# A change to a kernel

A Trainium2 kernel in raw Bass. Each change is traced through the code before it is run; then its result is given, and at the end why.

## The inputs

From the reference program:

~~~python
kernel_name = 'mk_prb_d2_jaxref_r4_83c490'
~~~

The reference program's inputs, by name, type and shape:

~~~text
L0_attn_x: float32 [32, 512, 256]
L0_attn_Wqkv: float32 [768, 256]
L0_attn_bqkv: float32 [768]
L0_attn_Wout: float32 [256, 256]
L0_attn_bout: float32 [256]
L0_ffn_weight: float32 [256, 256]
L0_ffn_aux_weight1: float32 [256, 256]
L0_ffn_aux_weight2: float32 [256, 256]
L0_ffn_bias: float32 [256]
L1_attn_W_x: float32 [256, 96]
L1_attn_W_dt: float32 [64, 256]
L1_attn_b_dt: float32 [256]
L1_attn_A_log: float32 [256, 16]
L1_attn_D: float32 [256]
L1_attn_W_out: float32 [256, 256]
L1_attn_b_out: float32 [256]
L1_ffn_enc_w: float32 [256, 512]
L1_ffn_enc_b: float32 [512]
L1_ffn_s2c_w: float32 [512, 64]
L1_ffn_s2c_b: float32 [64]
L1_ffn_r_w1: float32 [64, 64]
L1_ffn_r_b1: float32 [64]
L1_ffn_r_w2: float32 [64, 8]
L1_ffn_r_b2: float32 [8]
L1_ffn_e_w1: float32 [8, 64, 256]
L1_ffn_e_b1: float32 [8, 256]
L1_ffn_e_w2: float32 [8, 256, 64]
L1_ffn_e_b2: float32 [8, 64]
L1_ffn_c2s_w: float32 [64, 512]
L1_ffn_c2s_b: float32 [512]
L1_ffn_dec_w: float32 [512, 256]
L1_ffn_dec_b: float32 [256]
L1_ffn_ln_g: float32 [256]
L1_ffn_ln_b: float32 [256]
~~~

## The kernel

This version passes the check below. Parts that the changes do not touch are left out, as marked.

~~~python
from contextlib import ExitStack
import concourse.bass as bass
from concourse import mybir
def layered_kernel(nc, x_in, w, out):
    F32 = mybir.dt.float32
    BF16 = mybir.dt.bfloat16
    ALU = mybir.AluOpType
    ACT = mybir.ActivationFunctionType
    AX = mybir.AxisListType
    B, L, D = x_in.shape
    P = 128
    T = L // P
    KC = D // P
    H, WINDOW = 16, 64
    DH = D // H
    HH = P // DH
    G = 4
    KW = P + WINDOW
    NEG = -1e30
    N_STATES = w["L1_attn_A_log"].shape[1]
    RANK = w["L1_attn_W_dt"].shape[0]
    XD = RANK + 2 * N_STATES
    HID = w["L1_ffn_enc_w"].shape[1]
    MH = HID // P
    E, MD, EH = w["L1_ffn_e_w1"].shape
    EK = EH // P
    Q = 4
    NQ = N_STATES // Q
    LN_EPS = 1e-5
    SCAN_EPS = 1e-12
    UNITS = [(hf, a, t) for hf in range(KC) for a in range(HH // G) for t in range(T)]
    SCANS = [(c, q) for c in range(T) for q in range(NQ)]
    NU, NS = len(UNITS), len(SCANS)
    ctx = ExitStack()
    with ctx:
        def sb(name, shape, dt=F32):
            return ctx.enter_context(nc.sbuf_tensor(name, shape, dt))
        ident = sb("ident", [P, P])
        ident16 = sb("ident16", [P, P], BF16)
        ones = sb("ones", [P, P])
        ones16 = sb("ones16", [P, P], BF16)
        upto = sb("upto", [P, P])
        after = sb("after", [P, P])
# ... lines 44 to 64 left out
        decay = sb("decay", [P, N_STATES, D])
# ... lines 66 to 78 left out
        qT = sb("qT", [P, KC, L])
        kT = sb("kT", [P, KC, WINDOW + L])
        vh = sb("vh", [P, T, H, 2 * DH])
        th = sb("th", [P, T, D])
        pr = [sb(f"pr{i}", [P, G, 2 * P]) for i in range(2)]
        prT = [sb(f"prT{i}", [P, G, 2, P]) for i in range(2)]
        aT = sb("aT", [P, KC, L])
        x1 = sb("x1", [P, T, D])
        big = sb("big", [P, 8 * 1024])
        qm = big[:, :].rearrange("p (h l) -> p h l", h=HH * KC)
        tmp = [big[:, 1024 * i:1024 * (i + 1)].rearrange("p (q d) -> p q d", q=Q) for i in range(8)]
        e_t, ee_t, f_t, x_t = tmp[0:2], tmp[2:4], tmp[4:6], tmp[6:8]
        stat = sb("stat", [P, T, 6])
        mv = sb("mv", [P, T, 2])
        rstd = sb("rstd", [P, T])
# ... lines 94 to 97 left out
        bc = sb("bc", [P, T, 2 * N_STATES])
        z = sb("z", [P, T, D])
        az = sb("az", [P, T, D])
        delta, gg = az, z
        dsum = sb("dsum", [P, 2, D])
        tail = sb("tail", [P, T, D])
        fsum = sb("fsum", [P, NQ, Q * D])
        ysum = sb("ysum", [P, T, D])
# ... lines 106 to 117 left out
        ps = [ctx.enter_context(nc.psum_tensor(f"ps{i}", [P, 1024], F32)) for i in range(4)]
        s_slot = [(2, 0, 1)[u % 3] for u in range(NU)]
        W_LOADS = 76
        C_ALL = 33
        WT_ALL = 82
        PER = {}
        def sem(name, per):
            s = ctx.enter_context(nc.semaphore(name))
            PER[id(s)] = per
            return s
# ... lines 128 to 131 left out
        wt = sem("wt", 0)
        x_in_s = sem("x_loaded", 16)
        stored = sem("stored", 16)
        passed = sem("passed", 0)
# ... lines 136 to 139 left out
        xn_s = [sem(f"xnorm{i}", T) for i in range(2)]
# ... lines 141 to 149 left out
        th_s = sem("th", 1)
# ... lines 151 to 167 left out
        bc_s = sem("bc", 1)
# ... lines 169 to 175 left out
        yu = sem("yu", 1)
        tail_ps = sem("tail_ps", 1)
        tail_s = sem("tail", 1)
        et = sem("et", NS)
        ee1 = sem("e", NS)
        ee2 = sem("e_eps", NS)
        f_s = sem("f", NS * Q)
        rc_s = sem("rc", NS)
        sc_ps = sem("scan_ps", NS)
        xx = sem("xx", NS * Q)
        fs = sem("fsum", NQ * (T - 1))
        ya = sem("yadd", NS * 3)
        yT_ps = sem("yT_ps", 1)
        yT_s = sem("yT", 1)
        y1_ps = sem("y1_ps", 1)
# ... lines 191 to 215 left out
        x_v = x_in.rearrange("b (t p) d -> b p t d", p=P)
# ... lines 217 to 227 left out
        nsel = big[0:N_STATES, 20 * D:20 * D + N_STATES * P].rearrange("p (n m) -> p n m", n=N_STATES)
        br = fsum[:, :, :].rearrange("p a b -> p (a b)")[:, 0:7 * 512].rearrange("p (k c) -> p k c", k=7)
        ROWS = (0, 32, 64)
        @block.sync
        def _(sp):
            def col(v):
                return v.rearrange("(m p) -> p m", p=P)
            def row(v):
                return v.rearrange("(a n) -> a n", a=1)
            sp.wait_ge(const, 7)
            loads = [
                (wqkv_n, w["L0_attn_Wqkv"].rearrange("(m p) c -> p m c", p=P)),
# ... lines 240 to 277 left out
            with nc.allow_non_contiguous_dma("small vectors, once"):
                for dst, src in loads:
                    sp.dma_start(dst, src).then_inc(w_in, 16)
            assert len(loads) == W_LOADS
            sp.sem_inc(stored, 16)
            sp.dma_start(xb[:, :, :], x_v[0]).then_inc(x_in_s, 16)
            with sp.Fori(0, B - 1) as it:
                def n(s, k):
                    return it * PER[id(s)] + k
                nxt = x_v[bass.ds(it + 1, 1)].rearrange("o p t d -> p (o t) d")
                dst = o_v[bass.ds(it, 1)].rearrange("o p t d -> p (o t) d")
                sp.wait_ge(xn_s[0], n(xn_s[0], T))
                sp.wait_ge(xth, n(xth, 1))
                sp.dma_start(xb[:, :, :], nxt).then_inc(x_in_s, 16)
                sp.wait_ge(out_s, n(out_s, T))
                sp.dma_start(dst, ob[:, :, :]).then_inc(stored, 16)
            sp.wait_ge(out_s, B * T)
            sp.dma_start(o_v[B - 1], ob[:, :, :]).then_inc(stored, 16)
            sp.wait_ge(stored, 16 * (B + 1))
        @block.gpsimd
        def _(pool):
            def keep(t, pattern, base, mult, fill, last=const):
                pool.affine_select(out=t, in_=t, compare_op=ALU.is_ge, fill=fill, base=base,
                                   pattern=pattern, channel_multiplier=mult).then_inc(cdone, 1)
            for t in (wr1[:, :], we1[:, :, :], wc2s[:, :], br, kT[:, :, :], vh[:, :, :, :], ob[:, 0:2, :]):
                pool.memset(t, 0.0).then_inc(const, 1)
# ... lines 304 to 328 left out
            keep(mask0[:, :, :], [[0, 2], [1, KW]], -WINDOW, 0, NEG)
            pool.wait_ge(w_in, 16 * W_LOADS)
            pool.wait_ge(wt, WT_ALL)
            with pool.Fori(0, B) as it:
                def n(s, k):
                    return it * PER[id(s)] + k
                def norm(i, eps):
                    pool.wait_ge(aggr[i], n(aggr[i], T))
                    pool.tensor_tensor(rstd[:, :], mv[:, :, 1], eps[:, :], ALU.add).then_inc(var[i], 1)
                    pool.wait_ge(var[i], n(var[i], 1))
                    pool.tensor_tensor(rstd[:, :], rstd[:, :], mhalf[:, :], ALU.pow).then_inc(rstd_s[i], 1)
                norm(0, eps1)
                for hf in range(KC):
                    for a in range(HH // G):
                        pool.wait_ge(q_s, n(q_s, hf + 1))
                        pool.tensor_tensor(qm[:, hf * HH + a * G:hf * HH + (a + 1) * G, :],
                                           qT[:, hf:hf + 1, :].to_broadcast([P, G, L]),
                                           headsel[:, a * G:(a + 1) * G].unsqueeze(2).to_broadcast([P, G, L]),
                                           ALU.mult).then_inc(qm_s, 1)
                for u, (hf, a, t) in enumerate(UNITS):
                    pool.wait_ge(prc_s, n(prc_s, u + 1))
                    p = pr[u % 2][:, :, WINDOW:2 * P]
                    pool.tensor_tensor(p, p, prc[:, u % 2, :].unsqueeze(2).to_broadcast([P, G, KW]),
                                       ALU.mult).then_inc(pn, 1)
                pool.wait_ge(th_s, n(th_s, 1))
                pool.tensor_tensor(x1[:, :, :], xb[:, :, :], th[:, :, :], ALU.add).then_inc(xth, 1)
                norm(1, eps1)
                pool.wait_ge(xn_s[1], n(xn_s[1], T))
                pool.tensor_tensor(ysum[:, :, :], xn2[:, :, :], d_all[:, :].unsqueeze(1).to_broadcast([P, T, D]),
                                   ALU.mult).then_inc(yu, 1)
                pool.wait_ge(delta_s, n(delta_s, 1))
                pool.tensor_tensor(dsum[:, 1, :], delta[:, 2, :], delta[:, 3, :], ALU.add).then_inc(dsum_s, 1)
                pool.wait_ge(dsum_s, n(dsum_s, 1))
                pool.tensor_tensor(dsum[:, 0, :], delta[:, 1, :], dsum[:, 1, :], ALU.add).then_inc(dsum_s, 1)
                pool.tensor_tensor(gg[:, :, :], delta[:, :, :], xn2[:, :, :], ALU.mult).then_inc(g_s, 1)
                for v, (c, q) in enumerate(SCANS):
                    if c < T - 1:
                        pool.wait_ge(f_s, n(f_s, Q * (v + 1)))
                        f = f_t[v % 2].rearrange("p q d -> p (q d)")
                        if c == 0:
                            pool.sem_inc(passed, 1)
                            pool.tensor_copy(fsum[:, q, :], f).then_inc(fs, 1)
                        else:
                            pool.wait_ge(sc_ps, n(sc_ps, v + 1))
                            pool.tensor_tensor(fsum[:, q, :], fsum[:, q, :], f, ALU.add).then_inc(fs, 1)
                    X = x_t[v % 2]
                    pool.wait_ge(xx, n(xx, Q * (v + 1)))
                    pool.tensor_tensor(X[:, 0:2, :], X[:, 0:2, :], X[:, 2:4, :], ALU.add).then_inc(ya, 1)
                    pool.wait_ge(ya, n(ya, 3 * v + 1))
                    pool.tensor_tensor(X[:, 0, :], X[:, 0, :], X[:, 1, :], ALU.add).then_inc(ya, 1)
                    pool.wait_ge(ya, n(ya, 3 * v + 2))
                    pool.tensor_tensor(ysum[:, c, :], ysum[:, c, :], X[:, 0, :], ALU.add).then_inc(ya, 1)
                norm(2, eps4)
        @block.scalar
        def _(act):
            act.wait_ge(w_in, 16 * W_LOADS)
            act.activation(aexp, alog, ACT.Exp).then_inc(wt, 1)
            act.mul(benc[:, :], benc[:, :], 0.5).then_inc(wt, 1)
            act.mul(bc2s[:, :], bc2s[:, :], 0.5).then_inc(wt, 1)
            act.mul(bqk[:, 0, :], bqk[:, 0, :], DH ** -0.5).then_inc(wt, 1)
            act.wait_ge(wt, WT_ALL)
            with act.Fori(0, B) as it:
                def n(s, k):
                    return it * PER[id(s)] + k
                act.wait_ge(xnT_ps[0], n(xnT_ps[0], 1))
                act.activation(xnT[:, :, :].rearrange("p k l -> p (k l)"), ps[0][:, :], ACT.Copy).then_inc(xnT_s[0], 1)
                for hf in range(KC):
                    act.wait_ge(q_ps, n(q_ps, 1))
                    act.activation(qT[:, hf, :], ps[1][:, hf * L:(hf + 1) * L], ACT.Identity, bias=bqk[:, 0, hf:hf + 1],
                                   scale=DH ** -0.5).then_inc(q_s, 1)
                for hf in range(KC):
                    act.wait_ge(k_ps, n(k_ps, 1))
                    act.activation(kT[:, hf, WINDOW:WINDOW + L], ps[2][:, hf * L:(hf + 1) * L], ACT.Identity,
                                   bias=bqk[:, 1, hf:hf + 1]).then_inc(k_s, 1)
                act.wait_ge(h_ps, n(h_ps, 1))
                act.activation(th[:, :, :].rearrange("p t d -> p (t d)"), ps[1][:, :], ACT.Tanh).then_inc(th_s, 1)
                for u, (hf, a, t) in enumerate(UNITS):
                    act.wait_ge(nmax_s, n(nmax_s, u + 1))
                    if u >= 2:
                        act.wait_ge(pT_ps, n(pT_ps, u - 1))
                    for i in range(G):
                        src = ps[s_slot[u]][:, 512 * (i // 2) + KW * (i % 2):512 * (i // 2) + KW * (i % 2) + KW]
                        act.activation(pr[u % 2][:, i, WINDOW:2 * P], src, ACT.Exp, bias=nmax[:, u % 2, i:i + 1],
                                       accum_out=psm[:, u % 2, i:i + 1]).then_inc(pexp, 1)
                act.wait_ge(pv, n(pv, NU))
                act.activation(aT[:, :, :].rearrange("p k l -> p (k l)"), ps[3][:, :], ACT.Copy).then_inc(aT_s, 1)
                act.wait_ge(xnT_ps[1], n(xnT_ps[1], 1))
                act.activation(xn2T[:, :, :].rearrange("p k l -> p (k l)"), ps[0][:, :], ACT.Copy).then_inc(xnT_s[1], 1)
                act.wait_ge(xd_ps, n(xd_ps, 1))
                act.activation(xdT[:, :], ps[1][0:XD, 0:L], ACT.Copy).then_inc(xd_s, 1)
                act.wait_ge(bc_ps, n(bc_ps, 1))
                act.activation(bc[:, :, :].rearrange("p t n -> p (t n)"), ps[1][:, 0:T * 2 * N_STATES], ACT.Copy).then_inc(bc_s, 1)
                act.preload_act_table_set("natural_log_exp_and_others")
                act.wait_ge(z_s, n(z_s, 1))
                act.activation(az[:, :, :], z[:, :, :], ACT.Abs).then_inc(az_s, 1)
                act.wait_ge(az_s, n(az_s, 1))
                act.activation(az[:, :, :], az[:, :, :], ACT.Exp, scale=-1.0).then_inc(ez_s, 1)
                act.wait_ge(ez_s, n(ez_s, 1))
                act.activation(az[:, :, :], az[:, :, :], ACT.Ln, bias=1.0).then_inc(lz_s, 1)
                act.wait_ge(tail_ps, n(tail_ps, 1))
                act.wait_ge(stored, n(stored, 16))
                act.activation(tail[:, :, :].rearrange("p t d -> p (t d)"), ps[0][:, :], ACT.Copy).then_inc(tail_s, 1)
                for v in range(NS):
                    act.wait_ge(et, n(et, v + 1))
                    act.activation(e_t[v % 2], e_t[v % 2], ACT.Exp, scale=-1.0).then_inc(ee1, 1)
                    act.wait_ge(ee1, n(ee1, v + 1))
                    if v >= 2:
                        act.wait_ge(xx, n(xx, Q * (v - 1)))
                    act.activation(ee_t[v % 2], e_t[v % 2], ACT.Ln, bias=SCAN_EPS).then_inc(ee2, 1)
                    act.wait_ge(ee2, n(ee2, v + 1))
                    act.activation(ee_t[v % 2], ee_t[v % 2], ACT.Exp, scale=-1.0).then_inc(rc_s, 1)
                act.preload_act_table_set("exp_and_others")
                act.wait_ge(yT_ps, n(yT_ps, 1))
                act.activation(yT[:, :, :].rearrange("p k l -> p (k l)"), ps[0][:, :], ACT.Copy).then_inc(yT_s, 1)
                for m in range(MH):
                    act.wait_ge(enc_ps, n(enc_ps, m // 2 + 1))
                    act.activation(hidT[:, m, :], ps[1 + m // 2][:, 512 * (m % 2):512 * (m % 2) + L], ACT.Tanh,
                                   bias=benc[:, m:m + 1], scale=0.5).then_inc(ts, 1)
                act.wait_ge(cont_ps, n(cont_ps, 1))
                act.activation(contT[:, :], ps[0][:, 0:L], ACT.Identity, bias=bs2c[:, :], scale=0.5).then_inc(cont_s, 1)
                act.wait_ge(rh_ps, n(rh_ps, 1))
                act.activation(rhT[0:MD, :], ps[0][0:MD, 512:512 + L], ACT.Relu, bias=br1[:, :]).then_inc(rh_s, 1)
                act.wait_ge(route, n(route, 2))
                act.activation(rt[:, 1, :], rt[:, 0, :], ACT.Exp).then_inc(rexp, 1)
                for e in range(E):
                    act.wait_ge(e1_ps, n(e1_ps, e + 1))
                    if e >= 2:
                        act.wait_ge(e2_ps, n(e2_ps, e - 1))
                    act.activation(eh[e % 2][:, 0, :], ps[e % 2][:, 0:L], ACT.Relu, bias=be1[:, e, 0:1]).then_inc(eha, 1)
                act.wait_ge(mT_ps, n(mT_ps, 1))
                act.activation(moeT[0:MD, :], ps[0][0:MD, 0:L], ACT.Copy).then_inc(mT_s, 1)
# ... lines 460 to 466 left out
        def _(dve):
            dve.wait_ge(w_in, 16 * W_LOADS)
            dve.wait_ge(cdone, C_ALL)
            k = 4
            dve.wait_ge(wt, k)
            def prep(i, out_ap, in_ap):
                dve.wait_ge(wt_ps, i + 1)
                dve.tensor_copy(out_ap, in_ap).then_inc(wt, 1)
            prep(0, wqkvT[:, 0, :], ps[0][:, 0:768])
            prep(1, wqkvT[:, 1, :], ps[1][:, 0:768])
# ... lines 477 to 480 left out
            prep(6, aT16, ps[2][0:N_STATES, 0:D])
            for j in range(4):
                prep(7 + j, decay[:, 4 * j:4 * j + 4, :].rearrange("p n d -> p (n d)"), ps[3 if j % 2 else 0][:, :])
            dve.wait_ge(wt_ps, 12)
            dve.scalar_tensor_tensor(out=bs2c[:, :], in0=ps[1][:, 512:513], scalar=0.5, in1=bs2c[:, :],
                                     op0=ALU.mult, op1=ALU.add).then_inc(wt, 1)
            for i in range(2):
                dve.scalar_tensor_tensor(out=br[:, BDEC, i * D:(i + 1) * D], in0=br[:, BDEC, i * D:(i + 1) * D], scalar=2.0,
                                         in1=ps[1][:, 0:D], op0=ALU.mult, op1=ALU.add).then_inc(wt, 1)
            dve.tensor_tensor(br[:, BOUT1, :], br[:, BOUT1, :], ob[:, 0:2, :].rearrange("p a d -> p (a d)"),
                              ALU.add).then_inc(wt, 1)
            k = 4 + 11 + 4
            dve.wait_ge(wt, k)
            part = [qT[:, :, :].rearrange("p k l -> p (k l)")[:, 256 * i:256 * (i + 1)].bitcast(BF16) for i in range(2)]
            for kk in range(7):
                for j, r in enumerate(ROWS):
                    dve.tensor_copy(part[0], br[:, kk, :]).then_inc(wt, 1)
                    k += 1
                    dve.wait_ge(wt, k)
                    dve.tensor_copy(biasrow[r:r + 1, kk, :], part[0][r:r + 1, :]).then_inc(wt, 1)
                    dve.tensor_tensor(br[:, kk, :], br[:, kk, :], part[0], ALU.subtract).then_inc(wt, 1)
                    k += 2
                    dve.wait_ge(wt, k)
            assert k == WT_ALL, k
            with dve.Fori(0, B) as it:
                def n(s, k):
                    return it * PER[id(s)] + k
                def norm(i, src, ready, need):
                    for t in range(T):
                        dve.wait_ge(ready, need(t))
                        dve.bn_stats(stat[:, t, :], src[:, t, :]).then_inc(stats[i], 1)
                    for t in range(T):
                        dve.wait_ge(stats[i], n(stats[i], t + 1))
                        dve.sem_inc(passed, 1)
                        dve.bn_aggr(mv[:, t, :], stat[:, t, :]).then_inc(aggr[i], 1)
                norm(0, xb, x_in_s, lambda t: n(x_in_s, 16))
                dve.wait_ge(rstd_s[0], n(rstd_s[0], 1))
                for t in range(T):
                    dve.tensor_scalar(xn[:, t, :], xb[:, t, :], mv[:, t, 0:1], rstd[:, t:t + 1], ALU.subtract,
                                      ALU.mult).then_inc(xn_s[0], 1)
                dve.wait_ge(v_ps, n(v_ps, 1))
                for par in range(2):
# ... lines 523 to 525 left out
                def row_max(u):
                    dve.wait_ge(s_ps, n(s_ps, u + 1))
                    src = ps[s_slot[u]][:, :].rearrange("p (b x) -> p b x", b=2)[:, :, 0:2 * KW]
                    dve.tensor_reduce(nmax[:, u % 2, :], src.rearrange("p b (i k) -> p b i k", i=2), AX.X, ALU.max,
                                      negate=True).then_inc(nmax_s, 1)
                row_max(0)
                row_max(1)
                for u, (hf, a, t) in enumerate(UNITS):
# ... lines 534 to 539 left out
                    w0 = 1 if t == 0 else 0
                    dve.tensor_copy(prT[u % 2][:, :, w0:2, :], src[:, :, w0:2, :]).then_inc(pT_s, 1)
                    if u + 2 < NU:
                        row_max(u + 2)
                dve.wait_ge(y0_ps, n(y0_ps, 1))
                dve.wait_ge(xth, n(xth, 1))
                dve.tensor_tensor(x1[:, :, :], x1[:, :, :], ps[0][:, :].rearrange("p (t d) -> p t d", t=T),
                                  ALU.add).then_inc(x1_s, 1)
                norm(1, x1, x1_s, lambda t: n(x1_s, 1))
                dve.wait_ge(rstd_s[1], n(rstd_s[1], 1))
                for t in range(T):
                    dve.tensor_scalar(xn2[:, t, :], x1[:, t, :], mv[:, t, 0:1], rstd[:, t:t + 1], ALU.subtract,
                                      ALU.mult).then_inc(xn_s[1], 1)
                dve.wait_ge(dt_ps, n(dt_ps, 1))
                dve.tensor_copy(z[:, :, :].rearrange("p t d -> p (t d)"), ps[2][:, :]).then_inc(z_s, 1)
                dve.wait_ge(lz_s, n(lz_s, 1))
                dve.scalar_tensor_tensor(out=delta[:, :, :], in0=z[:, :, :], scalar=0.0, in1=az[:, :, :], op0=ALU.max,
                                         op1=ALU.add).then_inc(delta_s, 1)
                def exponents(v):
                    c, q = SCANS[v]
                    if v >= 2:
                        dve.wait_ge(ee2, n(ee2, v - 1))
                    dve.tensor_tensor(e_t[v % 2], tail[:, c:c + 1, :].to_broadcast([P, Q, D]),
                                      decay[:, q * Q:(q + 1) * Q, :], ALU.mult).then_inc(et, 1)
                dve.wait_ge(tail_s, n(tail_s, 1))
                dve.wait_ge(g_s, n(g_s, 1))
                dve.wait_ge(bc_s, n(bc_s, 1))
                exponents(0)
                for v, (c, q) in enumerate(SCANS):
                    if v + 1 < NS:
                        exponents(v + 1)
                    dve.wait_ge(ee1, n(ee1, v + 1))
                    if v >= 2:
                        dve.wait_ge(sc_ps, n(sc_ps, v - 1))
                        if SCANS[v - 2][0] < T - 1:
                            dve.wait_ge(fs, n(fs, v - 1))
                    for i in range(Q):
                        s = q * Q + i
                        dve.scalar_tensor_tensor(out=f_t[v % 2][:, i, :], in0=e_t[v % 2][:, i, :],
                                                 scalar=bc[:, c, s:s + 1], in1=gg[:, c, :], op0=ALU.mult,
                                                 op1=ALU.mult).then_inc(f_s, 1)
                    dve.wait_ge(rc_s, n(rc_s, v + 1))
                    dve.wait_ge(sc_ps, n(sc_ps, v + 1))
                    if v >= 2:
                        dve.wait_ge(ya, n(ya, 3 * (v - 1)))
                    for i in range(Q):
                        s = q * Q + i
                        dve.scalar_tensor_tensor(out=x_t[v % 2][:, i, :], in0=ps[1 + v % 2][:, i * D:(i + 1) * D],
                                                 scalar=bc[:, c, N_STATES + s:N_STATES + s + 1],
                                                 in1=ee_t[v % 2][:, i, :], op0=ALU.mult, op1=ALU.mult).then_inc(xx, 1)
                dve.wait_ge(y1_ps, n(y1_ps, 1))
                dve.tensor_tensor(x1[:, :, :], x1[:, :, :], ps[3][:, :].rearrange("p (t d) -> p t d", t=T),
                                  ALU.add).then_inc(x2_s, 1)
                def step(k):
                    dve.wait_ge(route, n(route, k))
                lg = ps[0][:, 0:T * E].rearrange("p (t e) -> p t e", t=T)
                r3 = [rt[:, j, :].rearrange("p (t e) -> p t e", t=T) for j in range(8)]
                pr3 = [pair[:, j, :].rearrange("p (i e) -> p i e", e=E) for j in range(2)]
                dve.wait_ge(lg_ps, n(lg_ps, 1))
                dve.tensor_reduce(rs[:, 0, :], lg, AX.X, ALU.max).then_inc(route, 1)
                step(1)
                dve.tensor_tensor(r3[0], lg, rs[:, 0, :].unsqueeze(2).to_broadcast([P, T, E]), ALU.subtract).then_inc(route, 1)
                step(2)
                lj = r3[0].unsqueeze(2).to_broadcast([P, T, E, E])
# ... lines 604 to 650 left out
        def _(pe):
# ... lines 652 to 695 left out
            mm.then_inc(wt_ps, 1)
            pe.wait_ge(wt, WT_ALL)
            def bias(out_ap, k):
                pe.matmul(out_ap, ones16[:, :], biasrow[:, k, :], start=True, stop=False)
            def tiles(slot, lhsT, rhs, k_n, k):
                for t in range(T):
                    if t % 2 == 0:
                        bias(ps[slot][:, t * D:(t + 2) * D], k)
                    for c in range(k_n):
                        mm = pe.matmul(ps[slot][:, t * D:(t + 1) * D], lhsT[:, c, t * P:(t + 1) * P], rhs[:, c, :],
                                       start=False, stop=c == k_n - 1 and t % 2 == 1)
                return mm
            with pe.Fori(0, B) as it:
                def n(s, k):
                    return it * PER[id(s)] + k
                def turned(i, src):
                    for t in range(T):
                        pe.wait_ge(xn_s[i], n(xn_s[i], t + 1))
                        for c in range(KC):
                            mm = pe.transpose(ps[0][:, c * L + t * P:c * L + (t + 1) * P], src[:, t, c * P:(c + 1) * P],
                                              ident[:, :])
                    mm.then_inc(xnT_ps[i], 1)
                    pe.wait_ge(xnT_s[i], n(xnT_s[i], 1))
# ... lines 719 to 791 left out
                        mm = pe.matmul(ps[0][:, c * D:(c + 1) * D], ones[:, :], later, start=False, stop=True)
                mm.then_inc(tail_ps, 1)
                pe.wait_ge(bc_s, n(bc_s, 1))
                for v, (c, q) in enumerate(SCANS):
                    pe.wait_ge(f_s, n(f_s, Q * (v + 1)))
                    if v >= 2:
                        pe.wait_ge(xx, n(xx, Q * (v - 1)))
                    if c:
                        pe.wait_ge(fs, n(fs, v - NQ + 1))
                    for b in range(2):
                        o = ps[1 + v % 2][:, 512 * b:512 * (b + 1)]
                        mm = pe.matmul(o, upto[:, :], f_t[v % 2].rearrange("p q d -> p (q d)")[:, 512 * b:512 * (b + 1)],
                                       start=True, stop=c == 0)
                        if c:
                            mm = pe.matmul(o, ones[:, :], fsum[:, q, 512 * b:512 * (b + 1)], start=False, stop=True)
                    mm.then_inc(sc_ps, 1)
                pe.wait_ge(ya, n(ya, 3 * NS))
                for t in range(T):
                    for c in range(KC):
                        mm = pe.transpose(ps[0][:, c * L + t * P:c * L + (t + 1) * P], ysum[:, t, c * P:(c + 1) * P],
                                          ident[:, :])
                mm.then_inc(yT_ps, 1)
                pe.wait_ge(yT_s, n(yT_s, 1))
                tiles(3, yT, wo1, KC, BOUT1).then_inc(y1_ps, 1)
                pe.wait_ge(xx, n(xx, Q * NS))
                for m in range(MH):
                    for c in range(KC):
                        mm = pe.matmul(ps[1 + m // 2][:, 512 * (m % 2):512 * (m % 2) + L], wenc[:, c, m * P:(m + 1) * P],
# ... lines 820 to 827 left out
                pe.wait_ge(cont_s, n(cont_s, 1))
                pe.matmul(ps[0][0:MD, 512:512 + L], wr1[:, :], contT[:, :], start=True, stop=True).then_inc(rh_ps, 1)
                pe.wait_ge(rh_s, n(rh_s, 1))
                for t in range(T):
                    mm = pe.matmul(ps[0][:, t * E:(t + 1) * E], rhT[:, t * P:(t + 1) * P], wr2[:, :], start=True, stop=True)
                mm.then_inc(lg_ps, 1)
                def expert_in(e):
                    if e == 0:
                        pe.wait_ge(route, n(route, 2))
                    if e >= 2:
                        pe.wait_ge(eha, n(eha, e - 1))
                        pe.wait_ge(ehv, n(ehv, e - 1))
                    for k in range(EK):
                        mm = pe.matmul(ps[e % 2][:, 512 * k:512 * k + L], we1[:, e, k * P:(k + 1) * P], contT[:, :],
                                       start=True, stop=True)
                    mm.then_inc(e1_ps, 1)
# ... lines 844 to 871 left out
def kernel(**inputs):
# ... lines 873 to 878 left out
    for name in inputs:
        a = _np.ascontiguousarray(inputs[name])
        arrays[f"in_{name}_dram"] = a
        args[name] = nc.dram_tensor(f"in_{name}_dram", a.shape, _mybir.dt.from_np(a.dtype), kind="ExternalInput").ap()
    x = args.pop("L0_attn_x")
    out = nc.dram_tensor("out_0_dram", x.shape, _mybir.dt.float32, kind="ExternalOutput").ap()
# ... lines 885 to 888 left out
~~~

## The check

Each version is built for the chip and then run in the instruction-level simulator with its race detector on. The run must end, and the outputs must be finite and agree with the reference within bounds. A version can fail by a data race, a semaphore race, a deadlock, NaN or inf, wrong values, a read of memory that it has not written, or a refusal by the build. The simulator fills memory that was never written with NaN and refuses most reads of bytes that still belong to an earlier tile.

## Change 1, to the kernel above

~~~diff
--- before.py
+++ after.py
@@ -29,8 +29,8 @@
     LN_EPS = 1e-5
     SCAN_EPS = 1e-12
     UNITS = [(hf, a, t) for hf in range(KC) for a in range(HH // G) for t in range(T)]
-    SCANS = [(c, q) for c in range(T) for q in range(NQ)]
-    NU, NS = len(UNITS), len(SCANS)
+    NU = len(UNITS)
+    ZERO_FROM = 110.0
     ctx = ExitStack()
     with ctx:
         def sb(name, shape, dt=F32):
@@ -87,7 +87,14 @@
         big = sb("big", [P, 8 * 1024])
         qm = big[:, :].rearrange("p (h l) -> p h l", h=HH * KC)
         tmp = [big[:, 1024 * i:1024 * (i + 1)].rearrange("p (q d) -> p q d", q=Q) for i in range(8)]
-        e_t, ee_t, f_t, x_t = tmp[0:2], tmp[2:4], tmp[4:6], tmp[6:8]
+        e_t, ee_t = tmp[0:NQ], tmp[NQ:2 * NQ]
+        x_t = [p[:, :, :, :].rearrange("p q w l -> p q (w l)") for p in prT]
+        f_later = th[:, :, :]
+        x_later = qT[:, :, :].rearrange("p k (a d) -> p (k a) d", d=D)
+        least_a = sb("least_a", [P, NQ])
+        least_t = sb("least_t", [P, T - 1])
+        past = sb("past", [P, NQ, T - 1])
+        first_c = sb("first_c", [P, NQ], mybir.dt.int32)
         stat = sb("stat", [P, T, 6])
         mv = sb("mv", [P, T, 2])
         rstd = sb("rstd", [P, T])
@@ -119,7 +126,7 @@
         s_slot = [(2, 0, 1)[u % 3] for u in range(NU)]
         W_LOADS = 76
         C_ALL = 33
-        WT_ALL = 82
+        WT_ALL = 83
         PER = {}
         def sem(name, per):
             s = ctx.enter_context(nc.semaphore(name))
@@ -176,15 +183,25 @@
         yu = sem("yu", 1)
         tail_ps = sem("tail_ps", 1)
         tail_s = sem("tail", 1)
-        et = sem("et", NS)
-        ee1 = sem("e", NS)
-        ee2 = sem("e_eps", NS)
-        f_s = sem("f", NS * Q)
-        rc_s = sem("rc", NS)
-        sc_ps = sem("scan_ps", NS)
-        xx = sem("xx", NS * Q)
-        fs = sem("fsum", NQ * (T - 1))
-        ya = sem("yadd", NS * 3)
+        first_s = sem("first", 6)
+        et = sem("et", NQ)
+        ee1 = sem("e", NQ)
+        ee2 = sem("e_eps", NQ)
+        f_s = sem("f", NQ)
+        rc_s = sem("rc", NQ)
+        sc_ps = sem("scan_ps", NQ)
+        xx = sem("xx", NQ)
+        ya = sem("yadd", NQ * 3)
+        et_l = sem("et_later", 0)
+        e_l = sem("e_later", 0)
+        ln_l = sem("e_eps_later", 0)
+        rc_l = sem("rc_later", 0)
+        f_l = sem("f_later", 0)
+        ps_l = sem("scan_ps_later", 0)
+        x_l = sem("xx_later", 0)
+        fs_l = sem("fsum_later", 0)
+        y_l = sem("yadd_later", 0)
+        y_all = sem("y_all", 1)
         yT_ps = sem("yT_ps", 1)
         yT_s = sem("yT", 1)
         y1_ps = sem("y1_ps", 1)
@@ -228,6 +245,17 @@
         nsel = big[0:N_STATES, 20 * D:20 * D + N_STATES * P].rearrange("p (n m) -> p n m", n=N_STATES)
         br = fsum[:, :, :].rearrange("p a b -> p (a b)")[:, 0:7 * 512].rearrange("p (k c) -> p k c", k=7)
         ROWS = (0, 32, 64)
+        def first_tiles(eng, n):
+            eng.wait_ge(first_s, n(first_s, 6))
+            return [eng.value_load(first_c[P - 1:P, q:q + 1], min_val=0, max_val=T - 1) for q in range(NQ)]
+        def later_tiles(eng, c0, done, unit):
+            k = eng.snap(done)
+            for q in range(NQ):
+                with eng.If(c0[q] < T - 1):
+                    with eng.Fori(c0[q] + 1, T) as c:
+                        unit(q, c, k + (c - c0[q] - 1))
+                k = eng.snap(k + (T - 1) - c0[q])
+            eng.reg_mov(done, k)
         @block.sync
         def _(sp):
             def col(v):
@@ -284,12 +312,15 @@
             with sp.Fori(0, B - 1) as it:
                 def n(s, k):
                     return it * PER[id(s)] + k
-                nxt = x_v[bass.ds(it + 1, 1)].rearrange("o p t d -> p (o t) d")
+                after_it = sp.snap(it + 1)
+                nxt = x_v[bass.ds(after_it, 1)].rearrange("o p t d -> p (o t) d")
                 dst = o_v[bass.ds(it, 1)].rearrange("o p t d -> p (o t) d")
                 sp.wait_ge(xn_s[0], n(xn_s[0], T))
                 sp.wait_ge(xth, n(xth, 1))
+                sp.sem_inc(passed, 1)
                 sp.dma_start(xb[:, :, :], nxt).then_inc(x_in_s, 16)
                 sp.wait_ge(out_s, n(out_s, T))
+                sp.sem_inc(passed, 1)
                 sp.dma_start(dst, ob[:, :, :]).then_inc(stored, 16)
             sp.wait_ge(out_s, B * T)
             sp.dma_start(o_v[B - 1], ob[:, :, :]).then_inc(stored, 16)
@@ -329,6 +360,9 @@
             keep(mask0[:, :, :], [[0, 2], [1, KW]], -WINDOW, 0, NEG)
             pool.wait_ge(w_in, 16 * W_LOADS)
             pool.wait_ge(wt, WT_ALL)
+            pool.sem_inc(y_l, 3)
+            done = pool.alloc_register("later_pool")
+            pool.reg_mov(done, 0)
             with pool.Fori(0, B) as it:
                 def n(s, k):
                     return it * PER[id(s)] + k
@@ -361,23 +395,32 @@
                 pool.wait_ge(dsum_s, n(dsum_s, 1))
                 pool.tensor_tensor(dsum[:, 0, :], delta[:, 1, :], dsum[:, 1, :], ALU.add).then_inc(dsum_s, 1)
                 pool.tensor_tensor(gg[:, :, :], delta[:, :, :], xn2[:, :, :], ALU.mult).then_inc(g_s, 1)
-                for v, (c, q) in enumerate(SCANS):
-                    if c < T - 1:
-                        pool.wait_ge(f_s, n(f_s, Q * (v + 1)))
-                        f = f_t[v % 2].rearrange("p q d -> p (q d)")
-                        if c == 0:
-                            pool.sem_inc(passed, 1)
-                            pool.tensor_copy(fsum[:, q, :], f).then_inc(fs, 1)
-                        else:
-                            pool.wait_ge(sc_ps, n(sc_ps, v + 1))
-                            pool.tensor_tensor(fsum[:, q, :], fsum[:, q, :], f, ALU.add).then_inc(fs, 1)
-                    X = x_t[v % 2]
-                    pool.wait_ge(xx, n(xx, Q * (v + 1)))
+                c0 = first_tiles(pool, n)
+                for q in range(NQ):
+                    X = x_t[q % 2]
+                    pool.wait_ge(xx, n(xx, q + 1))
                     pool.tensor_tensor(X[:, 0:2, :], X[:, 0:2, :], X[:, 2:4, :], ALU.add).then_inc(ya, 1)
-                    pool.wait_ge(ya, n(ya, 3 * v + 1))
+                    pool.wait_ge(ya, n(ya, 3 * q + 1))
                     pool.tensor_tensor(X[:, 0, :], X[:, 0, :], X[:, 1, :], ALU.add).then_inc(ya, 1)
-                    pool.wait_ge(ya, n(ya, 3 * v + 2))
-                    pool.tensor_tensor(ysum[:, c, :], ysum[:, c, :], X[:, 0, :], ALU.add).then_inc(ya, 1)
+                    pool.wait_ge(ya, n(ya, 3 * q + 2))
+                    pool.sem_inc(passed, 1)
+                    y = ysum[:, bass.ds(c0[q], 1), :]
+                    pool.tensor_tensor(y, y, X[:, 0:1, :], ALU.add).then_inc(ya, 1)
+                def later(q, c, k):
+                    X = x_later
+                    pool.wait_ge(ps_l, k + 1)
+                    pool.tensor_tensor(fsum[:, q, :].rearrange("p (a d) -> p a d", a=Q),
+                                       fsum[:, q, :].rearrange("p (a d) -> p a d", a=Q), f_later, ALU.add).then_inc(fs_l, 1)
+                    pool.wait_ge(x_l, k + 1)
+                    pool.tensor_tensor(X[:, 0:2, :], X[:, 0:2, :], X[:, 2:4, :], ALU.add).then_inc(y_l, 1)
+                    pool.wait_ge(y_l, k * 3 + 4)
+                    pool.tensor_tensor(X[:, 0, :], X[:, 0, :], X[:, 1, :], ALU.add).then_inc(y_l, 1)
+                    pool.wait_ge(y_l, k * 3 + 5)
+                    pool.sem_inc(passed, 1)
+                    y = ysum[:, bass.ds(c, 1), :]
+                    pool.tensor_tensor(y, y, X[:, 0:1, :], ALU.add).then_inc(y_l, 1)
+                later_tiles(pool, c0, done, later)
+                pool.sem_inc(y_all, 1)
                 norm(2, eps4)
         @block.scalar
         def _(act):
@@ -387,6 +430,8 @@
             act.mul(bc2s[:, :], bc2s[:, :], 0.5).then_inc(wt, 1)
             act.mul(bqk[:, 0, :], bqk[:, 0, :], DH ** -0.5).then_inc(wt, 1)
             act.wait_ge(wt, WT_ALL)
+            done = act.alloc_register("later_act")
+            act.reg_mov(done, 0)
             with act.Fori(0, B) as it:
                 def n(s, k):
                     return it * PER[id(s)] + k
@@ -418,7 +463,6 @@
                 act.activation(xdT[:, :], ps[1][0:XD, 0:L], ACT.Copy).then_inc(xd_s, 1)
                 act.wait_ge(bc_ps, n(bc_ps, 1))
                 act.activation(bc[:, :, :].rearrange("p t n -> p (t n)"), ps[1][:, 0:T * 2 * N_STATES], ACT.Copy).then_inc(bc_s, 1)
-                act.preload_act_table_set("natural_log_exp_and_others")
                 act.wait_ge(z_s, n(z_s, 1))
                 act.activation(az[:, :, :], z[:, :, :], ACT.Abs).then_inc(az_s, 1)
                 act.wait_ge(az_s, n(az_s, 1))
@@ -428,16 +472,24 @@
                 act.wait_ge(tail_ps, n(tail_ps, 1))
                 act.wait_ge(stored, n(stored, 16))
                 act.activation(tail[:, :, :].rearrange("p t d -> p (t d)"), ps[0][:, :], ACT.Copy).then_inc(tail_s, 1)
-                for v in range(NS):
-                    act.wait_ge(et, n(et, v + 1))
-                    act.activation(e_t[v % 2], e_t[v % 2], ACT.Exp, scale=-1.0).then_inc(ee1, 1)
-                    act.wait_ge(ee1, n(ee1, v + 1))
-                    if v >= 2:
-                        act.wait_ge(xx, n(xx, Q * (v - 1)))
-                    act.activation(ee_t[v % 2], e_t[v % 2], ACT.Ln, bias=SCAN_EPS).then_inc(ee2, 1)
-                    act.wait_ge(ee2, n(ee2, v + 1))
-                    act.activation(ee_t[v % 2], ee_t[v % 2], ACT.Exp, scale=-1.0).then_inc(rc_s, 1)
-                act.preload_act_table_set("exp_and_others")
+                c0 = first_tiles(act, n)
+                for q in range(NQ):
+                    act.wait_ge(et, n(et, q + 1))
+                    act.activation(e_t[q], e_t[q], ACT.Exp, scale=-1.0).then_inc(ee1, 1)
+                for q in range(NQ):
+                    act.wait_ge(ee1, n(ee1, q + 1))
+                    act.activation(ee_t[q], e_t[q], ACT.Ln, bias=SCAN_EPS).then_inc(ee2, 1)
+                for q in range(NQ):
+                    act.wait_ge(ee2, n(ee2, q + 1))
+                    act.activation(ee_t[q], ee_t[q], ACT.Exp, scale=-1.0).then_inc(rc_s, 1)
+                def later(q, c, k):
+                    act.wait_ge(et_l, k + 1)
+                    act.activation(e_t[q], e_t[q], ACT.Exp, scale=-1.0).then_inc(e_l, 1)
+                    act.wait_ge(e_l, k + 1)
+                    act.activation(ee_t[q], e_t[q], ACT.Ln, bias=SCAN_EPS).then_inc(ln_l, 1)
+                    act.wait_ge(ln_l, k + 1)
+                    act.activation(ee_t[q], ee_t[q], ACT.Exp, scale=-1.0).then_inc(rc_l, 1)
+                later_tiles(act, c0, done, later)
                 act.wait_ge(yT_ps, n(yT_ps, 1))
                 act.activation(yT[:, :, :].rearrange("p k l -> p (k l)"), ps[0][:, :], ACT.Copy).then_inc(yT_s, 1)
                 for m in range(MH):
@@ -481,6 +533,9 @@
             prep(6, aT16, ps[2][0:N_STATES, 0:D])
             for j in range(4):
                 prep(7 + j, decay[:, 4 * j:4 * j + 4, :].rearrange("p n d -> p (n d)"), ps[3 if j % 2 else 0][:, :])
+            dve.wait_ge(wt, 4 + 11)
+            dve.tensor_reduce(least_a[:, :], decay[:, :, :].rearrange("p (q i) d -> p q (i d)", q=NQ), AX.X,
+                              ALU.min).then_inc(wt, 1)
             dve.wait_ge(wt_ps, 12)
             dve.scalar_tensor_tensor(out=bs2c[:, :], in0=ps[1][:, 512:513], scalar=0.5, in1=bs2c[:, :],
                                      op0=ALU.mult, op1=ALU.add).then_inc(wt, 1)
@@ -489,7 +544,7 @@
                                          in1=ps[1][:, 0:D], op0=ALU.mult, op1=ALU.add).then_inc(wt, 1)
             dve.tensor_tensor(br[:, BOUT1, :], br[:, BOUT1, :], ob[:, 0:2, :].rearrange("p a d -> p (a d)"),
                               ALU.add).then_inc(wt, 1)
-            k = 4 + 11 + 4
+            k = 4 + 11 + 5
             dve.wait_ge(wt, k)
             part = [qT[:, :, :].rearrange("p k l -> p (k l)")[:, 256 * i:256 * (i + 1)].bitcast(BF16) for i in range(2)]
             for kk in range(7):
@@ -502,6 +557,8 @@
                     k += 2
                     dve.wait_ge(wt, k)
             assert k == WT_ALL, k
+            done = dve.alloc_register("later_dve")
+            dve.reg_mov(done, 0)
             with dve.Fori(0, B) as it:
                 def n(s, k):
                     return it * PER[id(s)] + k
@@ -555,38 +612,65 @@
                 dve.wait_ge(lz_s, n(lz_s, 1))
                 dve.scalar_tensor_tensor(out=delta[:, :, :], in0=z[:, :, :], scalar=0.0, in1=az[:, :, :], op0=ALU.max,
                                          op1=ALU.add).then_inc(delta_s, 1)
-                def exponents(v):
-                    c, q = SCANS[v]
-                    if v >= 2:
-                        dve.wait_ge(ee2, n(ee2, v - 1))
-                    dve.tensor_tensor(e_t[v % 2], tail[:, c:c + 1, :].to_broadcast([P, Q, D]),
-                                      decay[:, q * Q:(q + 1) * Q, :], ALU.mult).then_inc(et, 1)
+                rows = slice(P - 32, P)
                 dve.wait_ge(tail_s, n(tail_s, 1))
+                dve.tensor_reduce(least_t[rows, :], tail[rows, 0:T - 1, :], AX.X, ALU.min).then_inc(first_s, 1)
+                for c in range(1, T - 1):
+                    dve.wait_ge(first_s, n(first_s, c))
+                    dve.tensor_tensor(least_t[rows, c:c + 1], least_t[rows, c:c + 1], least_t[rows, c - 1:c],
+                                      ALU.min).then_inc(first_s, 1)
+                dve.wait_ge(first_s, n(first_s, T - 1))
+                dve.tensor_tensor(past[rows, :, :], least_t[rows, :].unsqueeze(1).to_broadcast([32, NQ, T - 1]),
+                                  least_a[rows, :].unsqueeze(2).to_broadcast([32, NQ, T - 1]), ALU.mult).then_inc(first_s, 1)
+                dve.wait_ge(first_s, n(first_s, T))
+                dve.tensor_scalar(past[rows, :, :], past[rows, :, :], ZERO_FROM, None, ALU.is_gt).then_inc(first_s, 1)
+                dve.wait_ge(first_s, n(first_s, T + 1))
+                with nc.allow_low_precision("counts of at most three"):
+                    dve.tensor_reduce(first_c[rows, :], past[rows, :, :], AX.X, ALU.add).then_inc(first_s, 1)
+                c0 = first_tiles(dve, n)
+                def exponents(q, c):
+                    return dve.tensor_tensor(e_t[q], tail[:, bass.ds(c, 1), :].to_broadcast([P, Q, D]),
+                                             decay[:, q * Q:(q + 1) * Q, :], ALU.mult)
+                def inputs(q, c, dst):
+                    for i in range(Q):
+                        s = q * Q + i
+                        last = dve.scalar_tensor_tensor(out=dst[:, i, :], in0=e_t[q][:, i, :],
+                                                        scalar=bc[:, bass.ds(c, 1), s:s + 1].rearrange("p a n -> p (a n)"),
+                                                        in1=gg[:, bass.ds(c, 1), :].rearrange("p a d -> p (a d)"),
+                                                        op0=ALU.mult, op1=ALU.mult)
+                    return last
+                def outputs(q, c, slot, dst):
+                    for i in range(Q):
+                        s = N_STATES + q * Q + i
+                        last = dve.scalar_tensor_tensor(out=dst[:, i, :], in0=ps[slot][:, i * D:(i + 1) * D],
+                                                        scalar=bc[:, bass.ds(c, 1), s:s + 1].rearrange("p a n -> p (a n)"),
+                                                        in1=ee_t[q][:, i, :], op0=ALU.mult, op1=ALU.mult)
+                    return last
                 dve.wait_ge(g_s, n(g_s, 1))
                 dve.wait_ge(bc_s, n(bc_s, 1))
-                exponents(0)
-                for v, (c, q) in enumerate(SCANS):
-                    if v + 1 < NS:
-                        exponents(v + 1)
-                    dve.wait_ge(ee1, n(ee1, v + 1))
-                    if v >= 2:
-                        dve.wait_ge(sc_ps, n(sc_ps, v - 1))
-                        if SCANS[v - 2][0] < T - 1:
-                            dve.wait_ge(fs, n(fs, v - 1))
-                    for i in range(Q):
-                        s = q * Q + i
-                        dve.scalar_tensor_tensor(out=f_t[v % 2][:, i, :], in0=e_t[v % 2][:, i, :],
-                                                 scalar=bc[:, c, s:s + 1], in1=gg[:, c, :], op0=ALU.mult,
-                                                 op1=ALU.mult).then_inc(f_s, 1)
-                    dve.wait_ge(rc_s, n(rc_s, v + 1))
-                    dve.wait_ge(sc_ps, n(sc_ps, v + 1))
-                    if v >= 2:
-                        dve.wait_ge(ya, n(ya, 3 * (v - 1)))
-                    for i in range(Q):
-                        s = q * Q + i
-                        dve.scalar_tensor_tensor(out=x_t[v % 2][:, i, :], in0=ps[1 + v % 2][:, i * D:(i + 1) * D],
-                                                 scalar=bc[:, c, N_STATES + s:N_STATES + s + 1],
-                                                 in1=ee_t[v % 2][:, i, :], op0=ALU.mult, op1=ALU.mult).then_inc(xx, 1)
+                for q in range(NQ):
+                    exponents(q, c0[q]).then_inc(et, 1)
+                f_q = [fsum[:, q, :].rearrange("p (i d) -> p i d", i=Q) for q in range(NQ)]
+                def scan_out(q):
+                    dve.wait_ge(rc_s, n(rc_s, q + 1))
+                    dve.wait_ge(sc_ps, n(sc_ps, q + 1))
+                    if q >= 2:
+                        dve.wait_ge(ya, n(ya, 3 * (q - 1)))
+                    outputs(q, c0[q], 1 + q % 2, x_t[q % 2]).then_inc(xx, 1)
+                for q in range(NQ):
+                    dve.wait_ge(ee1, n(ee1, q + 1))
+                    inputs(q, c0[q], f_q[q]).then_inc(f_s, 1)
+                for q in range(NQ):
+                    scan_out(q)
+                def later(q, c, k):
+                    dve.wait_ge(y_l, k * 3 + 3)
+                    exponents(q, c).then_inc(et_l, 1)
+                    dve.wait_ge(e_l, k + 1)
+                    inputs(q, c, f_later).then_inc(f_l, 1)
+                    dve.wait_ge(rc_l, k + 1)
+                    dve.wait_ge(ps_l, k + 1)
+                    outputs(q, c, 1, x_later).then_inc(x_l, 1)
+                later_tiles(dve, c0, done, later)
                 dve.wait_ge(y1_ps, n(y1_ps, 1))
                 dve.tensor_tensor(x1[:, :, :], x1[:, :, :], ps[3][:, :].rearrange("p (t d) -> p t d", t=T),
                                   ALU.add).then_inc(x2_s, 1)
@@ -705,6 +789,8 @@
                         mm = pe.matmul(ps[slot][:, t * D:(t + 1) * D], lhsT[:, c, t * P:(t + 1) * P], rhs[:, c, :],
                                        start=False, stop=c == k_n - 1 and t % 2 == 1)
                 return mm
+            done = pe.alloc_register("later_pe")
+            pe.reg_mov(done, 0)
             with pe.Fori(0, B) as it:
                 def n(s, k):
                     return it * PER[id(s)] + k
@@ -792,20 +878,26 @@
                         mm = pe.matmul(ps[0][:, c * D:(c + 1) * D], ones[:, :], later, start=False, stop=True)
                 mm.then_inc(tail_ps, 1)
                 pe.wait_ge(bc_s, n(bc_s, 1))
-                for v, (c, q) in enumerate(SCANS):
-                    pe.wait_ge(f_s, n(f_s, Q * (v + 1)))
-                    if v >= 2:
-                        pe.wait_ge(xx, n(xx, Q * (v - 1)))
-                    if c:
-                        pe.wait_ge(fs, n(fs, v - NQ + 1))
+                c0 = first_tiles(pe, n)
+                for q in range(NQ):
+                    pe.wait_ge(f_s, n(f_s, q + 1))
+                    if q >= 2:
+                        pe.wait_ge(xx, n(xx, q - 1))
                     for b in range(2):
-                        o = ps[1 + v % 2][:, 512 * b:512 * (b + 1)]
-                        mm = pe.matmul(o, upto[:, :], f_t[v % 2].rearrange("p q d -> p (q d)")[:, 512 * b:512 * (b + 1)],
-                                       start=True, stop=c == 0)
-                        if c:
-                            mm = pe.matmul(o, ones[:, :], fsum[:, q, 512 * b:512 * (b + 1)], start=False, stop=True)
+                        mm = pe.matmul(ps[1 + q % 2][:, 512 * b:512 * (b + 1)], upto[:, :],
+                                       fsum[:, q, 512 * b:512 * (b + 1)], start=True, stop=True)
                     mm.then_inc(sc_ps, 1)
-                pe.wait_ge(ya, n(ya, 3 * NS))
+                pe.wait_ge(xx, n(xx, NQ))
+                def later(q, c, k):
+                    pe.wait_ge(f_l, k + 1)
+                    for b in range(2):
+                        pe.matmul(ps[1][:, 512 * b:512 * (b + 1)], ones[:, :], fsum[:, q, 512 * b:512 * (b + 1)],
+                                  start=True, stop=False)
+                        mm = pe.matmul(ps[1][:, 512 * b:512 * (b + 1)], upto[:, :],
+                                       f_later.rearrange("p q d -> p (q d)")[:, 512 * b:512 * (b + 1)], start=False, stop=True)
+                    mm.then_inc(ps_l, 1)
+                later_tiles(pe, c0, done, later)
+                pe.wait_ge(y_all, n(y_all, 1))
                 for t in range(T):
                     for c in range(KC):
                         mm = pe.transpose(ps[0][:, c * L + t * P:c * L + (t + 1) * P], ysum[:, t, c * P:(c + 1) * P],
@@ -813,7 +905,6 @@
                 mm.then_inc(yT_ps, 1)
                 pe.wait_ge(yT_s, n(yT_s, 1))
                 tiles(3, yT, wo1, KC, BOUT1).then_inc(y1_ps, 1)
-                pe.wait_ge(xx, n(xx, Q * NS))
                 for m in range(MH):
                     for c in range(KC):
                         mm = pe.matmul(ps[1 + m // 2][:, 512 * (m % 2):512 * (m % 2) + L], wenc[:, c, m * P:(m + 1) * P],
~~~

### Trace

1. Hunks in order.
- `SCANS`/`NS` go and `ZERO_FROM` comes.
- `e_t, ee_t` take all eight 1024-column pieces of `big`. `x_t` becomes a view of `prT`, `f_later` of `th`, `x_later` of `qT`. Small tiles `least_a`, `least_t`, `past` and `first_c` are new.
- `WT_ALL` is 83.
- Scan semaphores count per `NQ`. `first_s`, the `*_l` set and `y_all` are new.
- `first_tiles` and `later_tiles` are new helpers.
- SP: a snapped index and two `passed` increments.
- Pool: `y_l` is preset to 3, there are four first-tile sums, then runtime loops, then `sem_inc(y_all, 1)`.
- ACT: table preloads removed, work regrouped in phases.
- DVE: `least_a` in preparation, the choice of first tile, new scan bodies.
- PE: the scan reads `fsum` directly, `later` uses `ps[1]`, and the waits on `ya` and on `xx` before the encoder change.

2. Sizes. D=256, T=4, Q=4 and NQ=4. `prT` is [128,4,2,128], so `x_t` is [128,4,256]. `th` is [128,4,256]. `qT` [128,2,512] gives [128,4,256]. `fsum[:, q, :]` is 1024 wide. All views fit, and SBUF growth is tens of bytes.

3. Does `wt` reach 83? ACT gives 4 and the preps 11, so `dve.wait_ge(wt, 4 + 11)` means that all of `decay` has landed. `least_a` adds 1 and the next four instructions reach 20. The row loop adds 7*3*3=63, for 83. The assert holds.

4. Does `first_s` reach 6? The reduce gives 1, the minima for c=1,2 give 2 and 3, the product 4, `is_gt` 5 and the count 6. Each reader waits for 1, 2, 3, 4 and 5 in turn. `first_tiles` waits for 6. Only rows 96..127 are written and only row 127 is loaded, so no unwritten byte is read. The result is 0..3, as the load's bounds require.

5. Is skipping tiles numerically sound? `tail` is the sum of later deltas, smallest at row 127 of a tile. A tile counts only if the running minimum times the minimum of `decay` exceeds 110. Then every `exp(-tail*decay)` in it is below about 1e-48, which is zero in fp32, so its inputs and outputs are zero. The cumulative sum may start at `c0[q]` with `upto` alone. Values hold.

6. First tiles. DVE writes `e_t[0..3]` (`et` 1..4) and ACT makes Exp, Ln and Exp in phases, each behind its own wait. DVE writes `fsum` q=0..3 after `ee1`. PE q=0 writes `ps[1]` and q=1 `ps[2]`. q=2 waits `xx`>=1, when `ps[1]` has been read; q=3 waits `xx`>=2. DVE q=2 waits `ya`>=3 before reusing `x_t[0]`, and q=3 waits `ya`>=6. No cycle appears.
The increment sits only on the last of four DVE instructions. The Trainium skill's PSUM page calls the VectorE queue strict FIFO, so the last one carries the rest.

7. Later tiles, with c0=1 for q=0: c=2 has k=0 and c=3 has k=1, and the next base is 0+3-1=2. If c0=3 the `If` skips and the base is unchanged. All four engines compute the same.
k=0: DVE waits `y_l`>=3, met by the preset. ACT goes through `et_l`, `e_l`, `ln_l` and `rc_l` 1. PE waits `f_l` 1 and writes `ps[1]` after `xx`>=4.
Pool waits `ps_l` 1 before rewriting `fsum`, then reaches `y_l` 4, 5 and 6. k=1: DVE waits 6, so Pool's reads of `th` and `qT` are over, and so is the `fsum` addition. That closes the unwaited `fs_l` for PE's next read.

8. Reused buffers against attention. `th` was read by Pool for `x1` before `xth`, which DVE waited for. `prT` was read by PE before `y0_ps`. `qT` was read for `qm`, earlier still. `qm` in `big` is finished before the scan. These close on `y0_ps` and `xth`.
In the next iteration `big` is rewritten by Pool, which has waited for `xx` or `x_l` and so follows the last read of `ee_t`.

9. The encoder wait is removed: may PE overwrite `ps[1]` and `ps[2]` too early? PE's own `pe.wait_ge(xx, n(xx, NQ))` covers the first tiles. For later ones Pool waits for `x_l` before it can reach `y_all`, and PE waits for `y_all`. This closes.

10. Is `ysum` complete when PE transposes it? Before, PE waited on `ya` 3*NS, which the last addition itself raised on completion. Now the last writes are `pool.tensor_tensor(y, y, X[:, 0:1, :], ALU.add).then_inc(y_l, 1)`, or with no later tile the q=3 addition raising `ya` to 12. Next come register and branch work, then `pool.sem_inc(y_all, 1)`. No `pool.wait_ge(y_l, ...)` or `pool.wait_ge(ya, ...)` for the last addition stands between.
The PSUM page of the Trainium skill states that semaphore operations run on the sequencer, which waits only for dispatch of earlier engine instructions; such an increment is no completion signal.

11. Could another edge close it? `pe.wait_ge(y_all, n(y_all, 1))` is PE's only wait before `pe.transpose(... ysum[:, t, ...])`. DVE waits for `ya` only up to 3*2=6 in `scan_out(3)`, and for `y_l` only before a further later trip. With one later trip left, say k=1, the values waited for are 7 and 8 on Pool; 9 is raised by the addition that writes `ysum[:, 3, :]` and nobody waits for it. With all c0=3, `ya`=12 is unwaited. Either way a Pool write of `ysum` and the PE read have no order.

12. Remaining places. SP's and Pool's `passed` increments are never waited for. The preset of `y_l` precedes Pool's loop, so its count is stable. Dropping the table preloads changes cost; the build inserts loads. Register use by `snap` and nested loops cannot be judged from the lines.

13. Weighing. The counts, views and arithmetic hold. The fault met is step 10: the last accumulation into `ysum` is unordered with PE's transpose, on every path through the runtime loops. The remaining doubt is whether a branch or the builder's `sem_inc` drains Pool. The forecast is a data race on `ysum`.

Verdict before the run: it fails with a data race (chance of passing: 35 in 100).

### Result

The version failed with a data race.

~~~text
RaceCondition: Single-core race (core 0)
READ(ysum) without proper synchronization with prior op WRITE(ysum) which is Pool instruction #91, but this READ is only synchronized with Pool instructions through #90.
Prior Instruction I-483 :  PL TensorTensor out=[dt.float32@ysum_set:R[Pool_tmp_488][[1024, 128], [1, 256]]] in=[dt.float32@ysum_set:R[Pool_tmp_488][[1024, 128], [1, 256]], dt.float32@qT_set:[[1024, 128], [1, 256]]] op=AluOpType.add  update:S[yadd_later]++1
Current Instruction I-3263 :  PE Matmult out=[dt.float32@ps0_set+384:[[1024, 128], [1, 128]]] in=[dt.float32@ident_set:[[128, 128], [1, 128]], dt.float32@ysum_set+768:[[1024, 128], [1, 128]]] start_tensor_calc=True stop_tensor_calc=True is_transpose=True tile_size=(128, 128) tile_position=(0, 0) 
~~~

## Why change 1 failed

Another version passed the same check. Against the failing version (the hunks that bear on the fault; 2 others are left out):

~~~diff
--- before.py
+++ after.py
@@ -201,7 +201,6 @@
         x_l = sem("xx_later", 0)
         fs_l = sem("fsum_later", 0)
         y_l = sem("yadd_later", 0)
-        y_all = sem("y_all", 1)
         yT_ps = sem("yT_ps", 1)
         yT_s = sem("yT", 1)
         y1_ps = sem("y1_ps", 1)
@@ -247,15 +246,16 @@
         ROWS = (0, 32, 64)
         def first_tiles(eng, n):
             eng.wait_ge(first_s, n(first_s, 6))
+            eng.sem_inc(passed, 1)
             return [eng.value_load(first_c[P - 1:P, q:q + 1], min_val=0, max_val=T - 1) for q in range(NQ)]
         def later_tiles(eng, c0, done, unit):
-            k = eng.snap(done)
             for q in range(NQ):
                 with eng.If(c0[q] < T - 1):
                     with eng.Fori(c0[q] + 1, T) as c:
-                        unit(q, c, k + (c - c0[q] - 1))
-                k = eng.snap(k + (T - 1) - c0[q])
-            eng.reg_mov(done, k)
+                        unit(q, c, eng.snap(done))
+                        eng.reg_add(done, done, 1)
+            k = eng.snap(done)
+            return k
         @block.sync
         def _(sp):
             def col(v):
@@ -420,7 +419,6 @@
                     y = ysum[:, bass.ds(c, 1), :]
                     pool.tensor_tensor(y, y, X[:, 0:1, :], ALU.add).then_inc(y_l, 1)
                 later_tiles(pool, c0, done, later)
-                pool.sem_inc(y_all, 1)
                 norm(2, eps4)
         @block.scalar
         def _(act):
@@ -896,8 +895,9 @@
                         mm = pe.matmul(ps[1][:, 512 * b:512 * (b + 1)], upto[:, :],
                                        f_later.rearrange("p q d -> p (q d)")[:, 512 * b:512 * (b + 1)], start=False, stop=True)
                     mm.then_inc(ps_l, 1)
-                later_tiles(pe, c0, done, later)
-                pe.wait_ge(y_all, n(y_all, 1))
+                k = later_tiles(pe, c0, done, later)
+                pe.wait_ge(ya, n(ya, 3 * NQ))
+                pe.wait_ge(y_l, k * 3 + 3)
                 for t in range(T):
                     for c in range(KC):
                         mm = pe.transpose(ps[0][:, c * L + t * P:c * L + (t + 1) * P], ysum[:, t, c * P:(c + 1) * P],
~~~

The message reports the last later-tile addition, `pool.tensor_tensor(y, y, X[:, 0:1, :], ALU.add).then_inc(y_l, 1)` (I-483, Pool #91), against PE's transpose of `ysum`. `ysum_set+768` with `ps0_set+384` is t=3, c=0.

Pool waits `y_l` at `k * 3 + 5`, which proves the preceding addition complete (likely #90). It then issues #91, and `pool.sem_inc(y_all, 1)` follows with no wait between. PE waits only `y_all` before reading `ysum`, so it is ordered through #90 and no further.

The deciding rule is the Trainium skill's, on its PSUM page: a semaphore increment by the sequencer follows dispatch of earlier engine instructions, not their completion. The message agrees.

The repair drops `y_all`. PE waits `ya` at 3 * NQ = 12 per iteration and `y_l` at `k * 3 + 3`, where `k` is the trip total that `later_tiles` now returns. With the preset of 3, K trips leave `y_l` at exactly 3K + 3. Both counts are raised by the additions themselves, so this is a cure, not a silenced check. The earlier kernel was protected likewise by `pe.wait_ge(ya, n(ya, 3 * NS))`.

By that page a chip is exposed too: PE may read `ysum` before the sum lands. Not run.

The trace in hindsight. Step 10 decided it, with the right pair and the right rule; step 11 excluded other edges.

One false detail, in step 11: of `y_l` value 9, "nobody waits for it". DVE's `dve.wait_ge(y_l, k * 3 + 3)` asks for 9 at k=2, which may come in the next batch iteration; that is after PE's read, so the race stands.

The result settles step 13's doubt whether a branch or `sem_inc` drains Pool: the checker credits PE only through #90. Step 13's "on every path" is shown for a path with a later tile; the case with all first tiles 3 was not run.

Step 12 left the register use of `snap` and nested loops open; the build accepted it, since the run reached the race detector.

To carry over. When a wait on counts raised by the producing instructions is replaced by one standalone `sem_inc` after runtime loops, check that the issuing engine first waits for its own last write. Without such a wait, the PSUM page allows only an engine-attached increment or a drain as a completion signal.
